# A change to a kernel

A Trainium2 kernel in raw Bass. Each change is traced through the code before it is run; then its result is given, and at the end why.

## The inputs

From the reference program:

~~~python
kernel_name = 'mk_flamingo_gated_d4_seqx_r8_b01a31'
~~~

The reference program's inputs, by name, type and shape:

~~~text
x: float32 [2, 512, 128]
ctx_768: float32 [2, 154, 96]
mask_1x1xSxS2_bk0: bool [1, 1, 512, 154]
g_xattn: float32 [4]
g_ffn: float32 [4]
L0_xattn_Wq: float32 [128, 1024]
L0_xattn_Wk: float32 [96, 1024]
L0_xattn_Wv: float32 [96, 1024]
L0_xattn_Wo: float32 [1024, 128]
L0_xattn_bo: float32 [128]
L0_ffn_weight: float32 [128, 128]
L0_ffn_bias: float32 [128]
L1_xattn_ln_gamma: float32 [128]
L1_xattn_ln_beta: float32 [128]
L1_xattn_Wq: float32 [128, 1024]
L1_xattn_Wkv: float32 [96, 2048]
L1_xattn_Wo: float32 [1024, 128]
L1_xattn_bo: float32 [128]
L1_ffn_sim_matrix: float32 [128, 16]
L1_ffn_gates: float32 [16]
L1_ffn_q_proj: float32 [16, 128, 64]
L1_ffn_k_proj: float32 [16, 128, 64]
L1_ffn_v_proj: float32 [16, 128, 64]
L1_ffn_o_proj: float32 [16, 64, 128]
L2_xattn_Wq: float32 [128, 128]
L2_xattn_Wk: float32 [128, 96]
L2_xattn_Wv: float32 [128, 96]
L2_xattn_Wo: float32 [128, 128]
L2_xattn_bo: float32 [128]
L2_ffn_shared_up: float32 [2, 64, 128]
L2_ffn_shared_down: float32 [2, 128, 64]
L2_ffn_routed_up: float32 [16, 64, 128]
L2_ffn_routed_down: float32 [16, 128, 64]
L2_ffn_router_w: float32 [16, 128]
L3_xattn_w_q: float32 [128, 128]
L3_xattn_b_q: float32 [128]
L3_xattn_w_k: float32 [96, 128]
L3_xattn_b_k: float32 [128]
L3_xattn_w_v: float32 [96, 128]
L3_xattn_b_v: float32 [128]
L3_xattn_w_o: float32 [128, 128]
L3_xattn_b_o: float32 [128]
L3_ffn_W_r: float32 [128, 128]
L3_ffn_W_k: float32 [128, 128]
L3_ffn_W_v: float32 [128, 128]
L3_ffn_mu_r: float32 [128]
L3_ffn_mu_k: float32 [128]
~~~

## The kernel

This version passes the check below. Parts that the changes do not touch are left out, as marked.

~~~python
import numpy as np
import concourse.bass as bass
from concourse import mybir
from concourse.alu_op_type import AluOpType as ALU
F32 = mybir.dt.float32
BF16 = mybir.dt.bfloat16
F16 = mybir.dt.float16
FP8 = mybir.dt.float8e4
U8 = mybir.dt.uint8
ACT = mybir.ActivationFunctionType
AX = mybir.AxisListType
P = 128
B, SEQ, C = 2, 512, 128
TILES = B * SEQ // P
TPB = SEQ // P
KEYS, KPAD = 154, 160
KREM = KPAD - P
CTX = 96
NE = 16
LN_EPS = 1e-5
LOWEST = -1e30
MASKED_ROW = 1e29
HEADS = [16, 16, 4, 16]
DIM = [64, 64, 32, 8]
UNITS = [h // 4 for h in HEADS]
UNIT0 = [TILES * sum(UNITS[:l]) for l in range(4)]
SCALE = [1.0 / float(np.sqrt(np.float32(d))) for d in DIM]
W128 = {}
W96 = {}
# ... lines 30 to 36 left out
W128_GROUPS = [
    [("ffn0T", 128), ("gamma", 1), ("beta", 1), ("wqT0", 1024), ("wo0", 1024)],
# ... lines 39 to 43 left out
NW128 = _lay(W128, [i for g in W128_GROUPS for i in g])
# ... lines 45 to 47 left out
GROUP_SHIFT = [0, 0, W128["wqT0"][0] - GROUP_AT[2], W128["wqT0"][0] + GROUP_AT[3] - GROUP_AT[2] - GROUP_AT[3]]
NW128_SB = NW128 + GROUP_SHIFT[3]
W96_ITEMS = [("ctx", B * KPAD), ("wk0", 1024), ("wv0", 1024), ("wk1", 1024), ("wv1", 1024),
             ("wk2", 128), ("wv2", 128), ("wk3", 128), ("wv3", 128)]
NW96 = _lay(W96, W96_ITEMS)
NROWS = _lay(ROWS, [("g", 8), ("bo0", C), ("bo1", C), ("bo2", C), ("bo3", C), ("ffn_bias", C), ("gates", NE)])
def build(nc, x, w128, w96, rows, mask, cf32, cbf, out):
    def sb(name, shape, dt=F32):
        return nc.alloc_sbuf_tensor(name, shape, dt)
    sems = {}
    def sem(name):
        sems[name] = nc.alloc_semaphore(name)
        return sems[name]
    X = sb("X", [P, TILES, C])
    w128_sb = sb("w128_sb", [P, NW128_SB])
    w96_sb = sb("w96_sb", [P, NW96])
    rows_sb = sb("rows_sb", [P, NROWS])
    cf_sb = sb("cf_sb", [P, P + 20])
    cb_sb = sb("cb_sb", [P, P + P + NE * P + 8 * P], BF16)
    mask_u8 = sb("mask_u8", [P, TPB, KEYS], U8)
    maskb = sb("maskb", [P, TPB, KEYS], BF16)
    tg = sb("tg", [P, 8])
    bo_tg = sb("bo_tg", [P, 4, C])
    half = sb("half", [P, 1])
    G = [sb(f"G{s}", [P, B, 16, KEYS]) for s in range(2)]
    VOM = [sb(f"VOM{s}", [P, B, 16, C]) for s in range(2)]
    VOR = [sb(f"VOR{s}", [P, B, 4, C]) for s in range(2)]
    KT = sb("KT", [P, 2, B, KPAD])
    VT = sb("VT", [P, 2, B, KPAD])
    st6 = sb("st6", [P, 2, 6])
    mv = sb("mv", [P, 2, 2])
    ve = sb("ve", [P, 2, 1])
    rstd = sb("rstd", [P, 2, 1])
    xn = sb("xn", [P, 2, C])
    xT = sb("xT", [P, 2, C])
    qT = sb("qT", [P, 2, C])
    E = sb("E", [P, 2, 4, KEYS])
    NM = sb("NM", [P, 2, 4, P])
    NR = sb("NR", [P, 2, 4, KREM])
    nm = sb("nm", [P, 2, 4])
    nmr = sb("nmr", [P, 2, 4])
    rs = sb("rs", [P, 2, 4])
    rr = sb("rr", [P, 2, 4])
    PTM = sb("PTM", [P, 2, 4, P])
    PTR = sb("PTR", [P, 2, P])
    x8 = sb("x8", [P, 2, C], FP8)
    x8b = sb("x8b", [P, 2, C], BF16)
    x8T = sb("x8T", [P, 2, C], BF16)
    w8T = sb("w8T", [P, C], BF16)
    u16 = sb("u16", [P, 2, C], F16)
    ub = sb("ub", [P, 2, C])
    YT = sb("YT", [P, B, 1 + SEQ])
    simN = sb("simN", [P, NE])
    sg = sb("sg", [P, NE])
    gt = [sb(f"gt{i}", [P, TPB, NE]) for i in range(8)]
    m8 = sb("m8", [P, TPB, 8])
    mr = sb("mr", [P, TPB, 8])
    col = [sb(f"col{i}", [P, TPB, 1]) for i in range(4)]
    T3 = sb("T3", [96, SEQ], BF16)
    t3a = sb("t3a", [NE, SEQ])
    t3b = sb("t3b", [NE, SEQ], BF16)
    q1 = sb("q1", [64, SEQ])
    k1 = sb("k1", [64, SEQ])
# ... lines 111 to 116 stand in the diff
        at += GROUP_SHIFT[max(i for i in range(4) if at >= GROUP_AT[i])]
        return w128_sb[:, at + off:at + off + (size if n is None else n)]
    def wc(name, n=None, off=0):
        at, size = W96[name]
        return w96_sb[0:CTX, at + off:at + off + (size if n is None else n)]
    at = W96["wk0"][0]
    ys, PC, PCT, ge = (w96_sb[:, at + i * 2 * SEQ:at + (i + 1) * 2 * SEQ].rearrange("p (s n) -> p s n", s=2) for i in range(4))
    def row(name):
        at, size = ROWS[name]
        return rows_sb[:, at:at + size]
    ident = cf_sb[:, 0:P]
    hm3 = cf_sb[:, P:P + 16]
    hm2 = cf_sb[:, P + 16:P + 20]
    identb = cb_sb[:, 0:P]
    causal = cb_sb[:, P:2 * P]
# ... lines 132 to 141 stand in the diff
             "f8", "f8b", "f8t_psum", "f8t_sb", "f0_psum", "f0_16", "f0_b",
             "y_psum", "y_sb", "sq", "sqs", "rns", "lg_psum", "gate", "gate_act", "rw_ready", "rwt_psum", "t3_step", "t3_ready",
             "r_psum", "ys_ready", "qkv_psum", "qkv_sb", "cs", "cmax", "cexp", "cnorm", "ct_psum", "ct_sb", "ca_psum", "cr", "adup_ready",
             "at_psum", "at_sb", "o_psum", "sim_sq", "sim_psum", "sim_ve", "sim_pw", "sim_ready", "sg_e", "sg_1", "sg_ready",
             "up_psum", "gelu_ready", "f3_a", "f3_b", "f3_rk", "f3_th", "f3_relu", "f3_k2", "f3_v", "f3_u")
    S = {n: sem(n) for n in names}
    def ln_index(phase, t, second=False):
        base = {"a0": 0, "f0": 8, "a1": 16, "f1": 32, "a2": 40, "f2": 48, "a3": 56, "f3": 64}[phase]
        return base + (2 * t + second if phase == "a1" else t)
    PHASES = ["a0", "f0", "a1", "f1", "a2", "f2", "a3", "f3"]
    def dve_ln_stats(dve, n, src):
        dve.bn_stats(st6[:, n % 2, :], src).then_inc(S["stats"], 1)
        dve.wait_ge(S["stats"], n + 1)
        dve.bn_aggr(mv[:, n % 2, :], st6[:, n % 2, :]).then_inc(S["mvs"], 1)
    def pool_ln(pool, n):
        pool.wait_ge(S["mvs"], n + 1)
        pool.tensor_scalar(ve[:, n % 2, :], mv[:, n % 2, 1:2], LN_EPS, 1.0, ALU.add, ALU.mult).then_inc(S["ves"], 1)
        pool.wait_ge(S["ves"], n + 1)
        pool.tensor_tensor(rstd[:, n % 2, :], ve[:, n % 2, :], half[:, :], ALU.pow).then_inc(S["rstds"], 1)
    def dve_ln_apply(dve, n, src, dst):
# ... lines 162 to 180 stand in the diff
            for j in range(2):
                r = slice(64 * j, 64 * j + 64)
# ... lines 183 to 190 stand in the diff
            if n >= 2 and blk % 2 == 0:
                pe.wait_ge(S["vor_sb"], n // 2)
            for b in range(B):
                for j in range(2):
                    r = slice(64 * j, 64 * j + 64)
                    wo = w(f"wo{l}", 128, 128 * blk)[r, :]
                    pe.matmul(bank[4 + 2 * j][:, b * C:(b + 1) * C], VT[r, n % 2, b, 0:P], wo, start=True, stop=True)
            for b in range(B):
                for j in range(2):
                    r = slice(64 * j, 64 * j + 64)
                    q = 32 * (2 * (blk % 2) + j)
# ... lines 202 to 235 stand in the diff
        pe.wait_ge(S["vt_sb"], n)
        if l == 2:
            pe.wait_ge(S["exps"], 2 + UNIT0[2])
            pe.wait_ge(S["ptm_sb"], UNIT0[2])
        pe.matmul(bank[0][:, 0:B * KPAD], wc(f"wk{l}"), wc("ctx"), start=True, stop=True)
        pe.matmul(bank[1][:, 0:B * KPAD], wc(f"wv{l}"), wc("ctx"), start=True, stop=True).then_inc(S["kv_psum"], 1)
        pe.wait_ge(S["vt_sb"], n + 1)
        pe.wait_ge(S["km_sb"], l - 1)
        for b in range(B):
            for g in range(UNITS[l]):
                k = KM0[l] + b * UNITS[l] + g
                pe.wait_ge(S["vom_sb"], 16 + k)
                pe.wait_ge(S["vor_sb"], 8 + k)
                wom = ge_wo(4 * g, 4)
                pe.matmul(bank[2][:, :], VT[:, n % 2, b, 0:P], wom, start=True, stop=True)
                for j in range(4):
                    mm = pe.matmul(bank[3][32 * j:32 * j + 32, 0:C], VT[:, n % 2, b, P:KPAD], ge_wo(4 * g + j, 1), start=True, stop=True)
                mm.then_inc(S["vo_psum"], 1)
    KM0 = [0, 0, 0, 2]
    def ge_wo(h, n):
        buf = (ys, PC, PCT, ge)[h // 4]
        return buf[:, 0, (h % 4) * C:(h % 4 + n) * C]
    def act_pre1(act, l):
        n = KV0[l]
        act.wait_ge(S["kv_psum"], n + 1)
        bias = w("bk3") if l == 3 else 0.0
        act.activation(KT[:, n % 2, :, :], bank[0][:, 0:B * KPAD].rearrange("p (b k) -> p b k", b=B), ACT.Identity,
                       bias=bias).then_inc(S["kt_sb"], 1)
    def dve_pre1(dve, l):
        n = KV0[l]
        hm = hm2 if l == 2 else hm3
        dve.wait_ge(S["kv_psum"], n + 1)
        vsrc = bank[1][:, 0:B * KPAD].rearrange("p (b k) -> p b k", b=B)
        if l == 3:
            dve.tensor_scalar(VT[:, n % 2, :, :], vsrc, w("bv3"), None, ALU.add).then_inc(S["vt_sb"], 1)
        else:
            dve.tensor_copy(VT[:, n % 2, :, :], vsrc).then_inc(S["vt_sb"], 1)
        for g in range(UNITS[l]):
            last = dve.tensor_tensor(ge_wo(4 * g, 4).rearrange("p (h c) -> p h c", h=4),
                                     w(f"wo{l}").unsqueeze(1).to_broadcast([P, 4, C]),
                                     hm[:, 4 * g:4 * g + 4].unsqueeze(2).to_broadcast([P, 4, C]), ALU.mult)
        last.then_inc(S["km_sb"], 1)
        dve.wait_ge(S["kt_sb"], n + 1)
        for b in range(B):
            last = dve.tensor_tensor(G[l % 2][:, b, 0:HEADS[l], :],
                                     KT[:, n % 2, b, 0:KEYS].unsqueeze(1).to_broadcast([P, HEADS[l], KEYS]),
                                     hm.unsqueeze(2).to_broadcast([P, HEADS[l], KEYS]), ALU.mult)
        last.then_inc(S["g_sb"], 1)
        for b in range(B):
            for g in range(UNITS[l]):
                k = KM0[l] + b * UNITS[l] + g
                dve.wait_ge(S["vo_psum"], 16 + k + 1)
                dve.tensor_copy(VOM[l % 2][:, b, 4 * g:4 * g + 4, :], bank[2][:, :].rearrange("p (h c) -> p h c", h=4)).then_inc(S["vom_sb"], 1)
                dve.tensor_copy(VOR[l % 2][:, b, g, :], bank[3][:, 0:C]).then_inc(S["vor_sb"], 1)
    def sview(u):
        return [bank[2 * (u % 2) + i] for i in range(2)]
    def pe_scores(pe, l, t, g):
        u = UNIT0[l] + UNITS[l] * t + g
        a = TILES * l + t
        pe.wait_ge(S["exps"], u + 1)
        if g == 0:
            pe.wait_ge(S["q_sb"] if l >= 2 else S["xt_sb"], (a + 1) if l < 2 else (a - 2 * TILES + 1))
            if t == 0:
                pe.wait_ge(S["g_sb"], KV0[l + 1])
                if l == 1:
                    pe.wait_ge(S["mask_ready"], 1)
        lhs = (qT if l >= 2 else xT)[:, t % 2, :]
        for i in range(2):
            dst = sview(u)[i][:, 0:2 * KEYS]
            h = 4 * g + 2 * i
            mm = pe.matmul(dst, lhs, G[l % 2][:, t // TPB, h:h + 2, :], start=True, stop=(l != 1))
            if l == 1:
                mm = pe.matmul(dst, identb, maskb[:, t % TPB, :].unsqueeze(1).to_broadcast([P, 2, KEYS]),
                               start=False, stop=True)
        mm.then_inc(S["scores"], 1)
    def dve_max(dve, l, t, g):
# ... lines 312 to 314 left out
        for i in range(2):
            last = dve.tensor_reduce((nmr if l == 1 else nm)[:, u % 2, 2 * i:2 * i + 2],
                                     sview(u)[i][:, 0:2 * KEYS].rearrange("p (h k) -> p h k", h=2), AX.X, ALU.max, negate=True)
        if l == 1:
            last.then_inc(S["rawmax"], 1)
            dve.wait_ge(S["rawmax"], u - UNIT0[1] + 1)
            last = dve.tensor_scalar(nm[:, u % 2, :], nmr[:, u % 2, :], MASKED_ROW, None, ALU.min)
        last.then_inc(S["negmax"], 1)
    def act_exp(act, l, t, g):
# ... lines 324 to 327 left out
        for j in range(4):
            a = act.activation(E[:, u % 2, j, 0:KEYS], sview(u)[j // 2][:, (j % 2) * KEYS:(j % 2 + 1) * KEYS], ACT.Exp,
                               bias=nm[:, u % 2, j:j + 1], accum_out=rs[:, u % 2, j:j + 1])
        a.then_inc(S["exps"], 1)
    def dve_norm(dve, l, t, g):
        u = UNIT0[l] + UNITS[l] * t + g
        dve.wait_ge(S["exps"], u + 3)
        dve.reciprocal(rr[:, u % 2, :], rs[:, u % 2, :]).then_inc(S["recips"], 1)
# ... lines 336 to 338 left out
        dve.tensor_tensor(NM[:, u % 2, :, :], E[:, u % 2, :, 0:P], r.to_broadcast([P, 4, P]), ALU.mult)
        dve.tensor_tensor(NR[:, u % 2, :, 0:KEYS - P], E[:, u % 2, :, P:KEYS], r.to_broadcast([P, 4, KEYS - P]), ALU.mult).then_inc(S["probs"], 1)
# ... lines 341 to 348 left out
    def act_ptm(act, l, t, g):
# ... lines 350 to 352 left out
        act.activation(PTM[:, u % 2, :, :], bank[4][:, :].rearrange("p (j q) -> p j q", j=4), ACT.Copy).then_inc(S["ptm_sb"], 1)
# ... lines 354 to 358 left out
    def pe_pv(pe, l, t, g):
# ... lines 360 to 369 left out
        for j in range(4):
            pe.matmul(o, PTM[:, u % 2, j, :], VOM[l % 2][:, t // TPB, 4 * g + j, :], start=(g == 0 and j == 0), stop=False)
        pe.matmul(o, PTR[:, u % 2, :], VOR[l % 2][:, t // TPB, g, :], start=False, stop=(g == UNITS[l] - 1)).then_inc(S["pv"], 1)
    XUPD = [0, 16, 26, 36]
    XDONE = {"a0": 10, "f0": 18, "a1": 26, "f1": 28, "a2": 36, "f2": 38, "a3": 46}
    def pool_xbias(pool, l, t):
        n = ln_index(f"a{l}", t)
        pool.wait_ge(S["lnout"], n + 1)
        if l == 0 and t == 0:
            pool.wait_ge(S["botg_ready"], 4)
        pool.tensor_tensor(X[:, t, :], X[:, t, :], bo_tg[:, l, :], ALU.add).then_inc(S["xbias"], 1)
    def dve_xupd(dve, l, t):
# ... lines 382 to 384 left out
        dve.scalar_tensor_tensor(X[:, t, :], bank[7][:, 0:C], tg[:, l:l + 1], X[:, t, :],
                                 ALU.mult, ALU.add).then_inc(S["xupd"], 1)
# ... lines 387 to 392 left out
    def dve_a_stats(dve, l, t):
        if xready(l, t):
            dve.wait_ge(S["xupd"], xready(l, t))
        elif t == 0:
# ... lines 397 to 424 left out
    def act_xT(act, l, t):
# ... lines 426 to 430 left out
        elif a - 2 * TILES >= 2:
            act.wait_ge(S["q_psum"], a - 2 * TILES - 1)
        src = bank[6][:, 0:P]
        if l == 1:
            act.activation(xT[:, t % 2, :], src, ACT.Identity, bias=w("beta"), scale=w("gamma")).then_inc(S["xt_sb"], 1)
        else:
            act.activation(xT[:, t % 2, :], src, ACT.Copy).then_inc(S["xt_sb"], 1)
# ... lines 438 to 442 left out
    def act_q(act, l, t):
# ... lines 444 to 450 left out
        if l == 3:
            act.activation(qT[:, t % 2, :], src, ACT.Identity, bias=bq_s[:, :], scale=SCALE[l]).then_inc(S["q_sb"], 1)
        else:
            act.activation(qT[:, t % 2, :], src, ACT.Copy, scale=SCALE[l]).then_inc(S["q_sb"], 1)
# ... lines 455 to 501 left out
    def dve_f0(dve):
        for t in range(TILES):
# ... lines 504 to 508 left out
            dve.tensor_copy(x8[:, t % 2, :], xn[:, t % 2, :], saturate=False).then_inc(S["f8"], 1)
# ... lines 510 to 516 left out
    def dve_f0_out(dve, t):
# ... lines 518 to 520 left out
        dve.tensor_tensor(ub[:, t % 2, :], u16[:, t % 2, :], row("ffn_bias"), ALU.add).then_inc(S["f0_b"], 1)
        dve.wait_ge(S["f0_b"], t + 1)
        dve.scalar_tensor_tensor(X[:, t, :], ub[:, t % 2, :], tg[:, 4:5], X[:, t, :], ALU.mult, ALU.add).then_inc(S["xupd"], 1)
    f0T = [bank[i][:, 0:64].bitcast(BF16) for i in range(2)]
    def pe_f0(pe):
        pe.wait_ge(S["w8_ready"], 1)
        pe.wait_ge(S["exps"], 2 + UNIT0[1])
        for t in range(TILES):
# ... lines 529 to 535 left out
            pe.matmul(bank[2 + t % 2][:, 0:C], x8T[:, t % 2, :], w8T[:, :], start=True, stop=True).then_inc(S["f0_psum"], 1)
    def act_f0(act):
        for t in range(TILES):
# ... lines 539 to 541 left out
            act.activation(x8T[:, t % 2, :], f0T[t % 2], ACT.Copy).then_inc(S["f8t_sb"], 1)
# ... lines 543 to 564 left out
    def act_y(act, f, b):
        for i in range(TPB):
# ... lines 567 to 574 left out
            act.activation(YT[:, b, 1 + i * P:1 + (i + 1) * P], bank[6 + t % 2][:, 0:P], ACT.Copy).then_inc(S["y_sb"], 1)
# ... lines 576 to 609 left out
    def pool_f1_norm(pool, b):
        pool.wait_ge(S["sq"], TPB * (b + 1))
        pool.tensor_scalar(sse[:, b, :, 0], ss[:, b, :, 0], 1e-24, 1.0, ALU.max, ALU.mult).then_inc(S["sqs"], 1)
# ... lines 613 to 615 left out
    def dve_gate1(dve, b):
        step = [13 * b]
        def link(ins):
            step[0] += 1
            ins.then_inc(S["gate"], 1)
            dve.wait_ge(S["gate"], step[0])
        dve.wait_ge(S["lg_psum"], b + 1)
        dve.wait_ge(S["rns"], b + 1)
        dve.wait_ge(S["sg_ready"], 1)
        lgp = bank[0][:, 0:TPB * NE].rearrange("p (t e) -> p t e", t=TPB)
        lg, ex, rp, fb, hard, wgt = (gt[i][:, :, :] for i in range(6))
        link(dve.tensor_tensor(gt[6][:, :, :], lgp, rn[:, b, :, :].to_broadcast([P, TPB, NE]), ALU.mult))
        link(dve.tensor_tensor(lg, gt[6][:, :, :], sg[:, :].unsqueeze(1).to_broadcast([P, TPB, NE]), ALU.subtract))
        link(dve.tensor_scalar(gt[6][:, :, :], lg, 0.0, None, ALU.max))
        for i in range(TPB):
            last = dve.max(m8[:, i, :], gt[0][:, i, :])
        link(last)
        link(dve.tensor_copy(mr[:, :, 0:2], m8[:, :, 0:2]))
        for i in range(TPB):
            last = dve.match_replace(gt[2][:, i, :], mr[:, i, :], gt[0][:, i, :], -3e38)
        link(last)
        link(dve.tensor_scalar(col[0][:, :, :], m8[:, :, 0:1], 0.0, None, ALU.is_le))
        link(dve.tensor_scalar(fb, rp, -1e38, None, ALU.is_lt))
        link(dve.tensor_tensor(rp, fb, col[0][:, :, :].to_broadcast([P, TPB, NE]), ALU.mult))
        link(dve.tensor_scalar(hard, lg, 0.0, None, ALU.is_gt))
        link(dve.tensor_tensor(fb, rp, hard, ALU.add))
        dve.wait_ge(S["gate_act"], b + 1)
        link(dve.tensor_tensor(wgt, fb, ex, ALU.mult))
        link(dve.tensor_reduce(col[1][:, :, 0], wgt, AX.X, ALU.add))
        dve.reciprocal(col[2][:, :, :], col[1][:, :, :]).then_inc(S["cr"], 1)
        dve.wait_ge(S["cr"], 5 * b + 1)
        dve.tensor_tensor(gt[7][:, :, :], wgt, col[2][:, :, :].to_broadcast([P, TPB, NE]), ALU.mult).then_inc(S["rw_ready"], 1)
    def act_gate1(act, b):
        act.wait_ge(S["gate"], 13 * b + 3)
        act.activation(gt[1][:, :, :], gt[6][:, :, :], ACT.Exp).then_inc(S["gate_act"], 1)
# ... lines 651 to 671 left out
    def dve_f1_ys(dve, b):
        for e in range(NE):
# ... lines 674 to 677 left out
            dve.tensor_tensor(ys[:, e % 2, :], YT[:, b, 1:], rbank(r)[:, :], ALU.mult).then_inc(S["ys_ready"], 1)
        dve.wait_ge(S["qkv_psum"], NE * (b + 1))
        dve.tensor_scalar(q1[:, :], bank[4][0:64, :], 0.125, None, ALU.mult)
# ... lines 681 to 707 left out
    def dve_f1_attn(dve, b):
        for i in range(TPB):
# ... lines 710 to 713 left out
            dve.reciprocal(col[2][:, i, :], col[1][:, i, :]).then_inc(S["cr"], 1)
# ... lines 715 to 718 left out
            dve.tensor_scalar(adup[:, :, :], bank[7][:, 0:64].unsqueeze(1).to_broadcast([P, 2, 64]), col[2][:, i, :], None,
                              ALU.mult).then_inc(S["adup_ready"], 1)
    def act_f1_attn(act, b):
        for i in range(TPB):
# ... lines 723 to 726 left out
            act.activation(PC[:, k % 2, 0:(i + 1) * P], bank[0][:, 0:(i + 1) * P], ACT.Exp, bias=col[3][:, i, :],
# ... lines 728 to 731 left out
            act.activation(PCT[:, k % 2, 0:(i + 1) * P], bank[1][:, 0:(i + 1) * P], ACT.Copy).then_inc(S["ct_sb"], 1)
            act.wait_ge(S["at_psum"], k + 1)
            act.activation(aT[:, i * P:(i + 1) * P], bank[6][:, 0:P], ACT.Copy).then_inc(S["at_sb"], 1)
# ... lines 735 to 749 left out
    def dve_f1_out(dve, b):
        for e in range(8):
# ... lines 752 to 757 left out
            dve.tensor_tensor(ys[:, e % 2, :], aT[:, :], rbank(r)[:, :], ALU.mult).then_inc(S["ys_ready"], 1)
        dve.wait_ge(S["o_psum"], 8 * (b + 1))
        dve_xupd_batch(dve, b, 5)
    def dve_xupd_batch(dve, b, gate, src=5):
        dve.scalar_tensor_tensor(X[:, TPB * b:TPB * (b + 1), :], bank[src][:, :].rearrange("p (t c) -> p t c", t=TPB),
                                 tg[:, gate:gate + 1], X[:, TPB * b:TPB * (b + 1), :], ALU.mult, ALU.add).then_inc(S["xupd"], 1)
    def dve_gate2(dve, b):
        m = 2 + b
        step = [26 + 6 * b]
        def link(ins):
            step[0] += 1
            ins.then_inc(S["gate"], 1)
            dve.wait_ge(S["gate"], step[0])
# ... lines 771 to 775 left out
        link(dve.tensor_reduce(col[1][:, :, 0], gt[1][:, :, :], AX.X, ALU.add))
        dve.reciprocal(col[2][:, :, :], col[1][:, :, :]).then_inc(S["cr"], 1)
        dve.wait_ge(S["cr"], 10 + b + 1)
        link(dve.tensor_tensor(gt[2][:, :, :], gt[1][:, :, :], col[2][:, :, :].to_broadcast([P, TPB, NE]), ALU.mult))
        for i in range(TPB):
            last = dve.max(m8[:, i, :], gt[2][:, i, :])
        link(last)
        link(dve.tensor_copy(mr[:, :, 0:4], m8[:, :, 0:4]))
        for i in range(TPB):
            last = dve.match_replace(gt[3][:, i, :], mr[:, i, :], gt[2][:, i, :], 0.0)
        last.then_inc(S["cnorm"], 1)
        dve.wait_ge(S["cnorm"], b + 1)
        dve.tensor_tensor(gt[7][:, :, :], gt[2][:, :, :], gt[3][:, :, :], ALU.subtract).then_inc(S["rw_ready"], 1)
    def act_gate2(act, b):
        act.wait_ge(S["gate"], 26 + 6 * b + 2)
        act.activation(gt[1][:, :, :], gt[0][:, :, :], ACT.Exp).then_inc(S["gate_act"], 1)
# ... lines 792 to 817 left out
                pe_select(pe, R2 + 8 * b + k, sel2[:, k, :], 2 + b + 1)
            down(k)
    def act_f2(act, b):
        for k in range(NUP):
            n = NUP * b + k
            act.wait_ge(S["up_psum"], n + 1)
            if n >= 2:
                p = n - 2
                if p % NUP == 0:
                    act.wait_ge(S["o_psum"], 16 + p + 1)
                else:
                    act.wait_ge(S["ys_ready"], R2 + 8 * (p // NUP) + p % NUP)
            act.activation(ge[:, n % 2, :], bank[6 + n % 2][:, :], ACT.Gelu).then_inc(S["gelu_ready"], 1)
    def dve_f2(dve, b):
        for k in range(1, NUP):
            r = R2 + 8 * b + k - 1
            dve.wait_ge(S["r_psum"], r + 1)
            dve.wait_ge(S["gelu_ready"], NUP * b + k + 1)
            q = 8 * b + k - 1
            if q >= 2:
                dve.wait_ge(S["o_psum"], 16 + NUP * ((q - 2) // 8) + (q - 2) % 8 + 2)
            dve.tensor_tensor(ys[:, q % 2, :], ge[:, (NUP * b + k) % 2, :], rbank(r)[:, :], ALU.mult).then_inc(S["ys_ready"], 1)
        dve.wait_ge(S["o_psum"], 16 + NUP * (b + 1))
        dve_xupd_batch(dve, b, 6)
    omr = sb("omr", [P, 2])
    def dve_f3_mix(dve, b):
        dve.wait_ge(S["y_sb"], 2 * TILES + TPB * (b + 1))
        if b >= 1:
            dve.wait_ge(S["f3_rk"], b)
        dve.tensor_scalar(PC[:, 0, :], YT[:, b, 0:SEQ], omr[:, 0:1], None, ALU.mult)
        dve.tensor_scalar(PC[:, 1, :], YT[:, b, 0:SEQ], omr[:, 1:2], None, ALU.mult).then_inc(S["f3_a"], 1)
        dve.wait_ge(S["f3_a"], b + 1)
        dve.scalar_tensor_tensor(ys[:, 0, :], YT[:, b, 1:], w("muR"), PC[:, 0, :], ALU.mult, ALU.add)
        dve.scalar_tensor_tensor(ys[:, 1, :], YT[:, b, 1:], w("muK"), PC[:, 1, :], ALU.mult, ALU.add).then_inc(S["f3_b"], 1)
    def pe_f3(pe, b):
        pe.wait_ge(S["f3_b"], b + 1)
        if b >= 1:
            pe.wait_ge(S["f3_relu"], b)
        pe.matmul(bank[0][:, :], w("wk"), ys[:, 1, :], start=True, stop=True)
        for i in range(TPB):
            mm = pe.matmul(bank[1][:, i * C:(i + 1) * C], ys[:, 0, i * P:(i + 1) * P], w("wr"), start=True, stop=True)
        mm.then_inc(S["f3_rk"], 1)
        pe.wait_ge(S["f3_k2"], b + 1)
        if b >= 1:
            pe.wait_ge(S["f3_u"], b)
        for i in range(TPB):
            mm = pe.matmul(bank[2][:, i * C:(i + 1) * C], ge[:, 1, i * P:(i + 1) * P], w("wv"), start=True, stop=True)
        mm.then_inc(S["f3_v"], 1)
    def act_f3(act, b):
        act.wait_ge(S["f3_rk"], b + 1)
        if b >= 1:
            act.wait_ge(S["f3_k2"], b)
        act.activation(ge[:, 0, :], bank[0][:, :], ACT.Relu)
        if b >= 1:
            act.wait_ge(S["f3_u"], b)
        act.activation(PCT[:, 0, :], bank[1][:, :], ACT.Tanh, scale=0.5).then_inc(S["f3_relu"], 1)
    def dve_f3_out(dve, b):
        dve.wait_ge(S["f3_relu"], b + 1)
        if b >= 1:
            dve.wait_ge(S["f3_v"], b)
        dve.tensor_tensor(ge[:, 1, :], ge[:, 0, :], ge[:, 0, :], ALU.mult).then_inc(S["f3_k2"], 1)
        dve.wait_ge(S["f3_v"], b + 1)
        dve.scalar_tensor_tensor(PCT[:, 1, :], PCT[:, 0, :], 1.0, bank[2][:, :], ALU.add, ALU.mult).then_inc(S["f3_u"], 1)
# ... lines 881 to 901 stand in the diff
            load(2)
            for b in range(B):
                sp.wait_ge(S["xupd"], XDONE["a3"] + b + 1)
                sp.dma_start(out.rearrange("b (t p) c -> p (b t) c", p=P)[:, TPB * b:TPB * (b + 1), :],
                             X[:, TPB * b:TPB * (b + 1), :]).then_inc(out_done, 16)
            sp.wait_ge(out_done, 16 * B)
        @block.gpsimd
        def _(pool):
            pool.memset(half[:, :], -0.5)
            pool.memset(half4[:, :], -0.5)
            pool.memset(NR[:, :, :, :], 0.0)
            pool.memset(T3[:, :], 0.0)
            pool.memset(YT[:, :, 0:1], 0.0)
            pool.memset(mr[:, :, :], 3e38).then_inc(S["setup_pool"], 1)
            pool.wait_ge(S["setup_pool"], 1)
            attention(0, pool, "pool")
            for t in range(TILES):
                pool_ln(pool, ln_index("f0", t))
            attention(1, pool, "pool")
            pool.wait_ge(S["sim_psum"], 1)
            pool.wait_ge(S["sim_ve"], 1)
            pool.tensor_tensor(simN[:, :], wt[2][:, 0:NE], wt[3][:, 0:NE], ALU.pow).then_inc(S["sim_pw"], 1)
            for b in range(B):
                for i in range(TPB):
                    pool_ln(pool, ln_index("f1", TPB * b + i))
                pool_f1_norm(pool, b)
            attention(2, pool, "pool")
            for b in range(B):
                for i in range(TPB):
                    pool_ln(pool, ln_index("f2", TPB * b + i))
            attention(3, pool, "pool")
            for b in range(B):
                for i in range(TPB):
                    pool_ln(pool, ln_index("f3", TPB * b + i))
        @block.scalar
# ... lines 937 to 951 stand in the diff
            attention(1, act, "act")
            for b in range(B):
                act_y(act, "f1", b)
                act_gate1(act, b)
                act_f1_attn(act, b)
            act_pre1(act, 2)
            act_pre1(act, 3)
            attention(2, act, "act")
            for b in range(B):
                act_y(act, "f2", b)
                act_gate2(act, b)
                act_f2(act, b)
            attention(3, act, "act")
            for b in range(B):
                act_y(act, "f3", b)
# ... lines 967 to 1004 stand in the diff
            dve.wait_ge(in_w[2], 16)
            dve.tensor_tensor(wt[1][:, 0:NE], w("sim"), w("sim"), ALU.mult).then_inc(S["sim_sq"], 1)
            dve.memset(wt[0][:, :], 1.0).then_inc(S["sim_sq"], 1)
            dve.wait_ge(S["sim_psum"], 1)
            dve.memset(wt[3][:, 0:NE], -0.5)
            dve.tensor_scalar(wt[2][:, 0:NE], bank[0][:, 0:NE], 1e-24, None, ALU.max).then_inc(S["sim_ve"], 1)
            dve.wait_ge(S["sim_pw"], 1)
            dve.tensor_tensor(simN[:, :], simN[:, :], w("sim"), ALU.mult).then_inc(S["sim_ready"], 1)
            for b in range(B):
                dve_y(dve, "f1", b)
                dve_gate1(dve, b)
                dve_t3(dve, b, R1 * b)
                dve_f1_ys(dve, b)
                dve_f1_attn(dve, b)
                dve_f1_out(dve, b)
            dve.wait_ge(in_w[3], 16)
            dve.memset(mr[:, :, :], -1.0)
            dve.tensor_scalar(omr[:, 0:1], w("muR"), -1.0, 1.0, ALU.mult, ALU.add)
            dve.tensor_scalar(omr[:, 1:2], w("muK"), -1.0, 1.0, ALU.mult, ALU.add)
            dve.tensor_scalar(bq_s[:, :], w("bq3"), SCALE[3], None, ALU.mult)
            dve_pre1(dve, 2)
            dve_pre1(dve, 3)
            attention(2, dve, "dve")
            for b in range(B):
                dve_y(dve, "f2", b)
                dve_gate2(dve, b)
                dve_t3(dve, 2 + b, R2 + 8 * b)
                dve_f2(dve, b)
            attention(3, dve, "dve")
            for b in range(B):
                dve_y(dve, "f3", b)
                dve_f3_mix(dve, b)
                dve_f3_out(dve, b)
        @block.tensor
        def _(pe):
# ... lines 1040 to 1047 stand in the diff
            attention(1, pe, "pe")
            pe.wait_ge(S["sim_sq"], 2)
            pe.matmul(bank[0][:, 0:NE], wt[0][:, :], wt[1][:, 0:NE], start=True, stop=True).then_inc(S["sim_psum"], 1)
            pe.wait_ge(S["sim_ready"], 1)
            for b in range(B):
                pe_y(pe, "f1", b)
                pe_logits(pe, "f1", b, simN[:, :])
                pe_rwT(pe, b)
                pe_f1_qkv(pe, b)
                for i in range(TPB):
                    pe_f1_scores(pe, b, i)
                    pe_f1_rest(pe, b, i)
                pe_f1_out(pe, b)
            pe_pre1(pe, 2)
            pe_pre1(pe, 3)
            attention(2, pe, "pe")
            for b in range(B):
                pe_y(pe, "f2", b)
                pe_logits(pe, "f2", b, w("router"))
                pe_rwT(pe, 2 + b)
                pe_f2(pe, b)
            attention(3, pe, "pe")
            for b in range(B):
                pe_y(pe, "f3", b)
                pe_f3(pe, b)
def layout(i):
    f = lambda k: np.asarray(i[k])
    w64 = lambda a: a.reshape(8, 128, a.shape[1]).transpose(1, 0, 2).reshape(128, -1)
    up = np.concatenate([f("L2_ffn_shared_up"), f("L2_ffn_routed_up")]).reshape(18 * 64, C)
    down = np.concatenate([f("L2_ffn_shared_down"), f("L2_ffn_routed_down")]).transpose(0, 2, 1).reshape(18 * 64, C)
    colv = lambda k: f(k).reshape(P, 1)
    parts = {
        "wqT0": w64(f("L0_xattn_Wq").T), "wo0": w64(f("L0_xattn_Wo")), "ffn0T": f("L0_ffn_weight").T,
        "gamma": colv("L1_xattn_ln_gamma"), "beta": colv("L1_xattn_ln_beta"),
        "wqT1": w64(f("L1_xattn_Wq").T), "wo1": w64(f("L1_xattn_Wo")),
        "sim": f("L1_ffn_sim_matrix"),
        "qk": np.concatenate([f("L1_ffn_q_proj"), f("L1_ffn_k_proj")], 2).transpose(1, 0, 2).reshape(C, -1),
        "v": f("L1_ffn_v_proj").transpose(1, 0, 2).reshape(C, -1),
        "o": w64(f("L1_ffn_o_proj").reshape(1024, C)),
        "wq2": f("L2_xattn_Wq").T, "wo2": f("L2_xattn_Wo").T,
        "wq3": f("L3_xattn_w_q"), "wo3": f("L3_xattn_w_o"),
        "bq3": colv("L3_xattn_b_q"), "bk3": colv("L3_xattn_b_k"), "bv3": colv("L3_xattn_b_v"),
        "muR": colv("L3_ffn_mu_r"), "muK": colv("L3_ffn_mu_k"),
        "router": f("L2_ffn_router_w").T, "up": up.T,
        "down": down.reshape(9, 128, C).transpose(1, 0, 2).reshape(128, -1),
        "wr": f("L3_ffn_W_r").T, "wk": f("L3_ffn_W_k").T, "wv": f("L3_ffn_W_v").T,
    }
    w128 = np.concatenate([parts[n] for n in W128], 1)
    ctx = np.zeros((B, KPAD, CTX), np.float32)
    ctx[:, :KEYS] = f("ctx_768")
    wkv = f("L1_xattn_Wkv")
    c96 = {"ctx": ctx.transpose(2, 0, 1).reshape(CTX, -1), "wk0": f("L0_xattn_Wk"), "wv0": f("L0_xattn_Wv"),
           "wk1": wkv[:, :1024], "wv1": wkv[:, 1024:], "wk2": f("L2_xattn_Wk").T, "wv2": f("L2_xattn_Wv").T,
           "wk3": f("L3_xattn_w_k"), "wv3": f("L3_xattn_w_v")}
    w96 = np.concatenate([c96[n] for n in W96], 1)
    rows = np.concatenate([f("g_xattn"), f("g_ffn"), f("L0_xattn_bo"), f("L1_xattn_bo"), f("L2_xattn_bo"),
                           f("L3_xattn_b_o"), f("L0_ffn_bias"), f("L1_ffn_gates")]).reshape(1, -1)
    mask = f("mask_1x1xSxS2_bk0")[0, 0]
    return {"x": f("x"), "w128": w128, "w96": w96, "rows": rows, "mask": mask, **constants()}
def constants():
    r = np.arange(P)
    cf = np.zeros((P, P + 20), np.float32)
    cf[:, :P] = np.eye(P)
# ... lines 1111 to 1114 left out
    cb[:, P:2 * P] = np.where(r[None, :] > r[:, None], LOWEST, 0.0)
# ... lines 1116 to 1120 left out
    return {"cf32": cf, "cbf": (cb.view(np.uint32) >> 16).astype(np.uint16)}
# ... lines 1122 to 1132 left out
~~~

## The check

Each version is built for the chip and then run in the instruction-level simulator with its race detector on. The run must end, and the outputs must be finite and agree with the reference within bounds. A version can fail by a data race, a semaphore race, a deadlock, NaN or inf, wrong values, a read of memory that it has not written, or a refusal by the build. The simulator fills memory that was never written with NaN and refuses most reads of bytes that still belong to an earlier tile. The race detector takes semaphore waits and drains, with what follows from them, as order. Queue order serves between TensorE's matmuls and transposes, except in the row-tile case below; on another engine it does not order a compute instruction's write after an earlier compute instruction's read, whatever the distance. It also counts as data races, when nothing orders them, two engines on one PSUM bank and 32-partition quadrant, reads included; two matmuls from different row tiles of one tiling mode into one bank and quadrant; and two Pool instructions in which different Q7 cores both read or both write the same 16 partitions, the cores being counted from each operand's start partition. A wait on an engine's compute instruction covers its earlier compute instructions. Most reads of SBUF or PSUM bytes last written under another tensor's name are refused, padding included.

## Change 1, to the kernel above

~~~diff
--- before.py
+++ after.py
@@ -111,6 +111,9 @@
     v1 = sb("v1", [P, TPB, 64])
     aT = sb("aT", [P, SEQ])
     adup = sb("adup", [P, 2, 64])
+    tgh = sb("tgh", [P, 1])
+    wt = [sb(f"wt{i}", [P, C]) for i in range(4)]
+    wf = [sb(f"wf{i}", [P, C], FP8) for i in range(2)]
     bank = [nc.alloc_psum_tensor(f"bank{i}", [P, 512], F32) for i in range(8)]
     def w(name, n=None, off=0):
         at, size = W128[name]
@@ -132,10 +135,10 @@
     sel1 = cb_sb[0:96, 2 * P:2 * P + NE * P].rearrange("p (e m) -> p e m", e=NE)
     sel2 = cb_sb[0:96, 2 * P + NE * P:].rearrange("p (e m) -> p e m", e=8)
     in_x, in_rows, in_c, in_mask = (sem(n) for n in ("in_x", "in_rows", "in_c", "in_mask"))
-    in_96 = [sem(f"in_96{i}") for i in range(2)]
+    in_96 = [sem(f"in_96{i}") for i in range(4)]
     in_w = [sem(f"in_w{i}") for i in range(4)]
     out_done = sem("out_done")
-    names = ("setup_pool", "mask_ready", "tgh_ready", "tg_ready", "botg_ready", "w8_step", "w8_ready",
+    names = ("warm_ready", "setup_pool", "mask_ready", "tgh_ready", "tg_ready", "botg_ready", "w8_step", "w8_ready",
              "kv_psum", "kt_sb", "vt_sb", "g_psum", "g_sb", "vo_psum", "vom_sb", "vor_sb", "km_sb",
              "stats", "mvs", "ves", "rstds", "lnout", "xt_psum", "xt_sb", "q_psum", "q_sb",
              "scores", "rawmax", "negmax", "exps", "recips", "probs", "pt_psum", "ptm_sb", "ptr_sb", "pv", "xbias", "xupd",
@@ -162,19 +165,31 @@
         dve.wait_ge(S["rstds"], n + 1)
         dve.tensor_scalar(dst, src, mv[:, n % 2, 0:1], rstd[:, n % 2, :], ALU.subtract, ALU.mult).then_inc(S["lnout"], 1)
     KV0 = [0, 8, 16, 17, 18]
-    def pe_pre16(pe, l):
-        def kv(blk):
-            n = KV0[l] + blk
+    WARM, WARM2 = 12, 2
+    warm = sb("warm", [P, 512], BF16)
+    HEAD2 = 8
+    def pe_pre16(pe):
+        def kv(n):
+            l, blk = divmod(n, HEAD2)
             if n >= 1:
                 pe.wait_ge(S["kt_sb"], n)
                 pe.wait_ge(S["vt_sb"], n)
+            if blk % 4 == 0:
+                pe.wait_ge(in_96[n // 4], 16 * (3 if n == 0 else 2))
             pe.matmul(bank[0][:, 0:B * KPAD], wc(f"wk{l}", 128, 128 * blk), wc("ctx"), start=True, stop=True)
             pe.matmul(bank[1][:, 0:B * KPAD], wc(f"wv{l}", 128, 128 * blk), wc("ctx"), start=True, stop=True).then_inc(S["kv_psum"], 1)
-        pe.wait_ge(in_96[l], 16)
+        pe.wait_ge(S["warm_ready"], 1)
+        for i in range(WARM):
+            pe.matmul(bank[7][:, :], warm[:, 0:P], warm[:, :], start=True, stop=True)
         kv(0)
-        pe.wait_ge(in_w[l], 16)
-        for blk in range(8):
-            n = KV0[l] + blk
+        for i in range(WARM2):
+            pe.matmul(bank[7][:, :], warm[:, 0:P], warm[:, :], start=True, stop=True)
+        for n in range(2 * HEAD2):
+            l, blk = divmod(n, HEAD2)
+            if l == 0 and blk % 4 == 0:
+                pe.wait_ge(in_w[0], 32 * (blk // 4 + 1))
+            elif blk == 0:
+                pe.wait_ge(in_w[1], 16)
             pe.wait_ge(S["kt_sb"], n + 1)
             if n >= 1:
                 pe.wait_ge(S["g_sb"], n)
@@ -183,8 +198,8 @@
                 mm = pe.matmul(bank[2 + j][:, 0:B * KEYS], w(f"wqT{l}", 128, 128 * blk)[r, :], KT[r, n % 2, :, 0:KEYS],
                                start=True, stop=True)
             mm.then_inc(S["g_psum"], 1)
-            if blk + 1 < 8:
-                kv(blk + 1)
+            if n + 1 < 2 * HEAD2:
+                kv(n + 1)
             pe.wait_ge(S["vt_sb"], n + 1)
             if n >= 1:
                 pe.wait_ge(S["vom_sb"], n)
@@ -202,34 +217,77 @@
                     mm = pe.matmul(bank[5 + 2 * j][q:q + 32, b * C:(b + 1) * C], VT[r, n % 2, b, P:KPAD],
                                    w(f"wo{l}", 128, 128 * blk)[r, :], start=True, stop=True)
             mm.then_inc(S["vo_psum"], 1)
-    def act_pre16(act, l):
-        for blk in range(8):
-            n = KV0[l] + blk
+    def act_pre16(act):
+        def kt(n):
             act.wait_ge(S["kv_psum"], n + 1)
             if n >= 2:
                 act.wait_ge(S["g_psum"], n - 1)
-            act.activation(KT[:, n % 2, :, :], bank[0][:, 0:B * KPAD].rearrange("p (b k) -> p b k", b=B), ACT.Copy, scale=SCALE[l]).then_inc(S["kt_sb"], 1)
+            act.activation(KT[:, n % 2, :, :], bank[0][:, 0:B * KPAD].rearrange("p (b k) -> p b k", b=B), ACT.Copy,
+                           scale=SCALE[n // HEAD2]).then_inc(S["kt_sb"], 1)
+        kt(0)
+        for n in range(2 * HEAD2):
+            l, blk = divmod(n, HEAD2)
             act.wait_ge(S["g_psum"], n + 1)
             for j in range(2):
-                a = act.activation(G[l % 2][:, :, 2 * blk + j, :], bank[2 + j][:, 0:B * KEYS].rearrange("p (b k) -> p b k", b=B), ACT.Copy)
+                a = act.activation(G[l][:, :, 2 * blk + j, :], bank[2 + j][:, 0:B * KEYS].rearrange("p (b k) -> p b k", b=B), ACT.Copy)
             a.then_inc(S["g_sb"], 1)
+            if n + 1 < 2 * HEAD2:
+                kt(n + 1)
+            if n == 2:
+                act.wait_ge(in_rows, 16)
+                act.activation(tg[:, :], row("g"), ACT.Tanh).then_inc(S["tg_ready"], 1)
+                act.activation(sg[:, :], row("gates"), ACT.Exp, scale=-1.0).then_inc(S["sg_e"], 1)
             if blk % 2:
                 act.wait_ge(S["vo_psum"], n + 1)
                 for h in range(4):
                     r = slice(32 * h, 32 * h + 32)
-                    last = act.activation(VOR[l % 2][r, :, blk // 2, :], bank[5 + 2 * (h % 2)][r, 0:B * C].rearrange("p (b c) -> p b c", b=B), ACT.Copy)
+                    last = act.activation(VOR[l][r, :, blk // 2, :], bank[5 + 2 * (h % 2)][r, 0:B * C].rearrange("p (b c) -> p b c", b=B), ACT.Copy)
                 last.then_inc(S["vor_sb"], 1)
-    def dve_pre16(dve, l):
-        for blk in range(8):
-            n = KV0[l] + blk
+    def dve_setup(dve):
+        dve.wait_ge(in_mask, 16)
+        dve.tensor_scalar(maskb[:, :, :], mask_u8[:, :, :], -LOWEST, LOWEST, ALU.mult, ALU.add).then_inc(S["mask_ready"], 1)
+        dve.wait_ge(S["tg_ready"], 1)
+        for l in range(4):
+            dve.tensor_scalar(bo_tg[:, l, :], row(f"bo{l}"), tg[:, l:l + 1], None, ALU.mult).then_inc(S["botg_ready"], 1)
+        dve.tensor_scalar(tgh[:, :], tg[:, 7:8], 0.5, None, ALU.mult).then_inc(S["tgh_ready"], 1)
+        dve.wait_ge(S["sg_e"], 1)
+        dve.tensor_scalar(wt[2][:, 0:NE], sg[:, :], 1.0, None, ALU.add).then_inc(S["sg_1"], 1)
+        dve.wait_ge(S["sg_1"], 1)
+        dve.reciprocal(sg[:, :], wt[2][:, 0:NE]).then_inc(S["sg_ready"], 1)
+        w8 = [0]
+        def step(ins):
+            w8[0] += 1
+            ins.then_inc(S["w8_step"], 1)
+            dve.wait_ge(S["w8_step"], w8[0])
+        dve.wait_ge(in_w[0], 80)
+        step(dve.tensor_scalar(wt[0][:, :], w("ffn0T"), 240.0, -240.0, ALU.min, ALU.max))
+        step(dve.tensor_copy(wf[0][:, :], wt[0][:, :], saturate=False))
+        step(dve.tensor_scalar(wt[0][:, :], w("ffn0T"), 448.0, -448.0, ALU.min, ALU.max))
+        step(dve.tensor_scalar(wt[1][:, :], wt[0][:, :], 0.5, None, ALU.mult))
+        step(dve.tensor_copy(wf[1][:, :], wt[1][:, :], saturate=False))
+        step(dve.tensor_tensor(wt[1][:, :], wt[0][:, :], wt[0][:, :], ALU.mult))
+        step(dve.tensor_scalar(wt[1][:, :], wt[1][:, :], 240.0 * 240.0, None, ALU.is_gt))
+        step(dve.scalar_tensor_tensor(wt[0][:, :], wf[1][:, :], 2.0, wt[1][:, :], ALU.mult, ALU.mult))
+        step(dve.tensor_scalar(wt[1][:, :], wt[1][:, :], -1.0, 1.0, ALU.mult, ALU.add))
+        step(dve.tensor_tensor(wt[1][:, :], wf[0][:, :], wt[1][:, :], ALU.mult))
+        dve.tensor_tensor(w8T[:, :], wt[0][:, :], wt[1][:, :], ALU.add).then_inc(S["w8_ready"], 1)
+    def dve_pre16(dve):
+        def vt(n):
             dve.wait_ge(S["kv_psum"], n + 1)
             if n >= 2:
                 dve.wait_ge(S["vo_psum"], n - 1)
             dve.tensor_copy(VT[:, n % 2, :, :], bank[1][:, 0:B * KPAD].rearrange("p (b k) -> p b k", b=B)).then_inc(S["vt_sb"], 1)
+        vt(0)
+        for n in range(2 * HEAD2):
+            l, blk = divmod(n, HEAD2)
+            if n + 1 < 2 * HEAD2:
+                vt(n + 1)
             dve.wait_ge(S["vo_psum"], n + 1)
             for j in range(2):
-                last = dve.tensor_copy(VOM[l % 2][:, :, 2 * blk + j, :], bank[4 + 2 * j][:, 0:B * C].rearrange("p (b c) -> p b c", b=B))
+                last = dve.tensor_copy(VOM[l][:, :, 2 * blk + j, :], bank[4 + 2 * j][:, 0:B * C].rearrange("p (b c) -> p b c", b=B))
             last.then_inc(S["vom_sb"], 1)
+            if n == 5:
+                dve_setup(dve)
     def pe_pre1(pe, l):
         n = KV0[l]
         pe.wait_ge(S["kt_sb"], n)
@@ -881,21 +939,29 @@
         dve.wait_ge(S["f3_u"], b + 1)
         dve.scalar_tensor_tensor(X[:, TPB * b:TPB * (b + 1), :], PCT[:, 1, :].rearrange("p (t c) -> p t c", t=TPB),
                                  tgh[:, :], X[:, TPB * b:TPB * (b + 1), :], ALU.mult, ALU.add).then_inc(S["xupd"], 1)
-    tgh = sb("tgh", [P, 1])
-    wt = [sb(f"wt{i}", [P, C]) for i in range(4)]
-    wf = [sb(f"wf{i}", [P, C], FP8) for i in range(2)]
     with nc.Block() as block:
         @block.sync
         def _(sp):
             def load(i):
                 at, to, shift = GROUP_AT[i], GROUP_AT[i + 1], GROUP_SHIFT[i]
                 sp.dma_start(w128_sb[:, at + shift:to + shift], w128[:, at:to]).then_inc(in_w[i], 16)
-            first = W96["wk1"][0]
-            sp.dma_start(w96_sb[0:CTX, 0:first], w96[:, 0:first]).then_inc(in_96[0], 16)
-            load(0)
-            sp.dma_start(w96_sb[0:CTX, first:], w96[:, first:]).then_inc(in_96[1], 16)
+            def load96(i, *spans):
+                for lo, n in spans:
+                    sp.dma_start(w96_sb[0:CTX, lo:lo + n], w96[:, lo:lo + n]).then_inc(in_96[i], 16)
+            k0, v0, k1_, v1_, rest = (W96[n][0] for n in ("wk0", "wv0", "wk1", "wv1", "wk2"))
+            load96(0, (0, k0), (k0, 512), (v0, 512))
+            for i in range(2):
+                for name in ("wqT0", "wo0"):
+                    lo = W128[name][0] + 512 * i
+                    sp.dma_start(w128_sb[:, lo:lo + 512], w128[:, lo:lo + 512]).then_inc(in_w[0], 16)
+                if i == 0:
+                    load96(1, (k0 + 512, 512), (v0 + 512, 512))
+            load96(2, (k1_, 512), (v1_, 512))
+            load(1)
+            load96(3, (k1_ + 512, 512), (v1_ + 512, NW96 - v1_ - 512))
+            sp.dma_start(w128_sb[:, 0:W128["wqT0"][0]], w128[:, 0:W128["wqT0"][0]]).then_inc(in_w[0], 16)
             sp.dma_start(X[:, :, :], x.rearrange("b (t p) c -> p (b t) c", p=P)).then_inc(in_x, 16)
-            load(1)
+            sp.dma_start(cb_sb[:, :], cbf.bitcast(BF16)).then_inc(in_c, 16)
             load(3)
             sp.wait_ge(S["g_psum"], 16)
             sp.wait_ge(S["vo_psum"], 16)
@@ -937,15 +1003,10 @@
         def _(act):
             act.dma_start(rows_sb[:, :], rows.to_broadcast([P, NROWS])).then_inc(in_rows, 16)
             act.dma_start(cf_sb[:, :], cf32).then_inc(in_c, 16)
-            act.dma_start(cb_sb[:, :], cbf.bitcast(BF16)).then_inc(in_c, 16)
             act.dma_start(mask_u8[:, :, :], mask.rearrange("(t p) k -> p t k", p=P)).then_inc(in_mask, 16)
             act.sem_inc(S["exps"], 2)
             act.sem_inc(S["ptm_sb"], 2)
-            act.wait_ge(in_rows, 16)
-            act.activation(tg[:, :], row("g"), ACT.Tanh).then_inc(S["tg_ready"], 1)
-            act.activation(sg[:, :], row("gates"), ACT.Exp, scale=-1.0).then_inc(S["sg_e"], 1)
-            act_pre16(act, 0)
-            act_pre16(act, 1)
+            act_pre16(act)
             act.wait_ge(S["setup_pool"], 1)
             attention(0, act, "act")
             act_f0(act)
@@ -967,38 +1028,11 @@
                 act_f3(act, b)
         @block.vector
         def _(dve):
+            dve.memset(warm[:, :], 0.0).then_inc(S["warm_ready"], 1)
             dve.sem_inc(S["ptr_sb"], 2)
             dve.sem_inc(S["xupd"], 2)
-            dve.wait_ge(in_mask, 16)
-            dve.tensor_scalar(maskb[:, :, :], mask_u8[:, :, :], -LOWEST, LOWEST, ALU.mult, ALU.add).then_inc(S["mask_ready"], 1)
-            dve.wait_ge(S["tg_ready"], 1)
-            for l in range(4):
-                dve.tensor_scalar(bo_tg[:, l, :], row(f"bo{l}"), tg[:, l:l + 1], None, ALU.mult).then_inc(S["botg_ready"], 1)
-            dve.tensor_scalar(tgh[:, :], tg[:, 7:8], 0.5, None, ALU.mult).then_inc(S["tgh_ready"], 1)
-            dve.wait_ge(S["sg_e"], 1)
-            dve.tensor_scalar(wt[2][:, 0:NE], sg[:, :], 1.0, None, ALU.add).then_inc(S["sg_1"], 1)
-            dve.wait_ge(S["sg_1"], 1)
-            dve.reciprocal(sg[:, :], wt[2][:, 0:NE]).then_inc(S["sg_ready"], 1)
-            w8 = [0]
-            def step(ins):
-                w8[0] += 1
-                ins.then_inc(S["w8_step"], 1)
-                dve.wait_ge(S["w8_step"], w8[0])
-            dve.wait_ge(in_w[0], 16)
-            step(dve.tensor_scalar(wt[0][:, :], w("ffn0T"), 240.0, -240.0, ALU.min, ALU.max))
-            step(dve.tensor_copy(wf[0][:, :], wt[0][:, :], saturate=False))
-            step(dve.tensor_scalar(wt[0][:, :], w("ffn0T"), 448.0, -448.0, ALU.min, ALU.max))
-            step(dve.tensor_scalar(wt[1][:, :], wt[0][:, :], 0.5, None, ALU.mult))
-            step(dve.tensor_copy(wf[1][:, :], wt[1][:, :], saturate=False))
-            step(dve.tensor_tensor(wt[1][:, :], wt[0][:, :], wt[0][:, :], ALU.mult))
-            step(dve.tensor_scalar(wt[1][:, :], wt[1][:, :], 240.0 * 240.0, None, ALU.is_gt))
-            step(dve.scalar_tensor_tensor(wt[0][:, :], wf[1][:, :], 2.0, wt[1][:, :], ALU.mult, ALU.mult))
-            step(dve.tensor_scalar(wt[1][:, :], wt[1][:, :], -1.0, 1.0, ALU.mult, ALU.add))
-            step(dve.tensor_tensor(wt[1][:, :], wf[0][:, :], wt[1][:, :], ALU.mult))
-            dve.tensor_tensor(w8T[:, :], wt[0][:, :], wt[1][:, :], ALU.add).then_inc(S["w8_ready"], 1)
-            dve_pre16(dve, 0)
+            dve_pre16(dve)
             dve.wait_ge(S["setup_pool"], 1)
-            dve_pre16(dve, 1)
             attention(0, dve, "dve")
             dve_f0(dve)
             attention(1, dve, "dve")
@@ -1040,8 +1074,7 @@
             pe.sem_inc(S["pt_psum"], 2)
             pe.sem_inc(S["pv"], 2)
             pe.sem_inc(S["xt_psum"], 2)
-            pe_pre16(pe, 0)
-            pe_pre16(pe, 1)
+            pe_pre16(pe)
             pe.wait_ge(in_c, 32)
             attention(0, pe, "pe")
             pe_f0(pe)
~~~

### Trace

1. The hunks, in order.
 - `tgh`, `wt`, `wf` are allocated earlier, under the same names and shapes.
 - `in_96` grows to four semaphores; `warm_ready` is added.
 - `pe_pre16` becomes one loop over n = 0..15. It adds 12 + 2 warm matmuls into bank[7], a new buffer `warm` [128, 512] BF16, and new waits on `in_96[n // 4]` and `in_w[0]`.
 - `act_pre16` merges both layers, runs `kt(n + 1)` ahead, and takes in the `tg`/`sg` activations at n == 2.
 - `dve_setup` takes over the setup code; `dve_pre16` merges both layers, runs `vt(n + 1)` ahead, and calls the setup at n == 5.
 - The sync loads are cut into pieces: `in_96[0..3]` and `in_w[0]` receive several DMAs each, and `cb_sb` moves to the sync queue.
 - Scalar, vector and tensor streams call the merged functions.

2. New buffer `warm`. It is written by `dve.memset(warm[:, :], 0.0).then_inc(S["warm_ready"], 1)` and read after `pe.wait_ge(S["warm_ready"], 1)`. Stationary is 128 columns, moving 512 columns, output 512 fp32, which is exactly one bank. BF16 operands in SBUF and an fp32 PSUM output are legal. The growth is 1 KiB per partition. Closed by the wait.

3. Do the warm matmuls collide in bank[7]? The next writer is `bank[5 + 2 * j]` with j = 1, also TensorE and later in its queue. The first reader is ACT's VOR copy after `act.wait_ge(S["vo_psum"], n + 1)` at n = 1, and the increment sits on a later matmul. The warm matmuls use all 128 rows, not a row tile of the 64-row mode. With `start=True` on both sides, no stale sum enters.

4. Pipeline of KT and bank[0]. n = 0: PE kv(0) raises kv_psum to 1; ACT `kt(0)` needs 1 and sets kt_sb 1; PE's G matmuls set g_psum 1. PE kv(1) needs kt_sb 1 and vt_sb 1. ACT then copies G, sets g_sb 1, and `kt(1)` needs kv_psum 2. n = 1: PE needs kt_sb 2, g_sb 1. n = 2: `kt(2)` needs g_psum 1 before rewriting KT slot 0, whose reader was block 0. Last trip: n = 15 issues no `kt(16)`. No circular wait, and slots are released by g_psum.

5. Could the DVE run-ahead deadlock? `vt(0)` needs kv_psum 1. At n = 0, `vt(1)` needs kv_psum 2, issued by PE before vo(0), so nothing in PE waits on VOM yet. vo(0) needs vt_sb 1. At n = 1, `vt(2)` needs kv_psum 3 and vo_psum 1; PE's kv(2) precedes vo(1) and needs vt_sb 2, already given. vo(1) needs vom_sb 1, given at DVE's trip 0. For n = 7 to 8 the same numbers run on, G[0] to G[1], VOM[0] to VOM[1], `divmod` giving l = 1, blk = 0. ACT at odd blk waits vo_psum n + 1 after `kt(n + 1)`; PE's kv(n + 1) comes before vo(n), so that wait is reached. It holds.

6. Setup at DVE n == 5. It waits on in_mask, tg_ready (ACT at n == 2, after in_rows), sg_e and `in_w[0]` at 80. The sync engine issues all of these loads with no compute wait before them, and ACT's n == 2 does not need DVE's trip 5. So DVE is only delayed. `wt[2]`, `sg`, `tgh` and `bo_tg` keep their waits.

7. Layer-1 gamma/beta now arrive with the fifth `in_w[0]` DMA. Do ACT's later reads follow it? DVE waits for 80, then w8_ready; `pe_f0` waits w8_ready, and ACT's layer-1 work follows PE's f0 output. The full-total wait of 80 closes it.

8. `in_96` counts. `load96(0, ...)` has three spans: 48, and PE waits 16 * 3 at n = 0. `in_96[1]`, `[2]`, `[3]` have two spans each: 32, waited 16 * 2 at n = 4, 8, 12. Spans: wk0 columns 0–511 and 512–1023 and the same for wv0; wk1 and wv1 likewise, the last span running to NW96. Four blocks of 128 fill 512. Each wait is for the full total of its semaphore, so no partial count can satisfy it.

9. `in_w[0]` counts. The sync engine issues, in order: wqT0 first half, wo0 first half, wqT0 second half, wo0 second half, and finally the columns before wqT0, all with `.then_inc(in_w[0], 16)`. The total is 80. PE waits `pe.wait_ge(in_w[0], 32 * (blk // 4 + 1))`, which is 32 at n = 0 and 64 at n = 4; only DVE's 80 is a full total. Is anything between the second and third of these DMAs holding the third back? Between them stand only `load96(1, ...)` issues. No `sp.wait_ge` appears before `sp.wait_ge(S["g_psum"], 16)`. All five may be in flight together.

10. Does the shared sync queue order them? The Trainium skill's DMA page states that completion is not FIFO per issuing engine, that a DMA's increment of 16 is made of pieces from engines finishing independently, and that two in-flight DMAs on one semaphore can satisfy an intermediate count before the earlier one has landed. It asks for one semaphore per in-flight slot. So 32 can be reached with pieces of, say, wqT0's second half, while wo0's first half is still moving. The wait at n = 0 can be met by different increments. The wait at 64 has the same defect with the fifth DMA.

11. Does another wait close it? Before the n = 0 reads of `wqT0` PE waits on warm_ready, `in_96[0]`, `in_w[0]` and kt_sb. kt_sb derives from kv_psum, which depends on the w96 loads only. Nothing else covers the w128 halves. The consequence would be a racing read of wqT0 or wo0, but the ambiguous wait itself is the prior fault.

12. `in_c`: cf_sb from scalar and cb_sb from sync give 32, and `pe.wait_ge(in_c, 32)` is the full total. `load(1)` and `load(3)` have own semaphores, so `pe.wait_ge(in_w[1], 16)` is exact. `load(2)` keeps its g_psum and vo_psum waits at 16, by which time the reads of wqT0/wo0 are complete. Sound.

13. Weighing: the pipelines, slots and setup order hold, and no build rule seems broken. The partial waits 32 and 64 on `in_w[0]`, with five unordered DMAs in flight, do not depend on timing to be ambiguous. The data race on w128_sb follows from it and ranks second. The forecast is a semaphore race report on `in_w[0]`.

Verdict before the run: it fails with a semaphore race (chance of passing: 8 in 100).

### Result

The version failed with a semaphore race.

~~~text
SemaphoreRace: PE (I-4652) waits for semaphore $108 in_w0 >= 32, which can be met by SP (I-55) (incremented it to 16), SP (I-56) (incremented it to 32) and also by SP (I-60) (incremented it to 64), SP (I-66) (incremented it to 80): on hardware the wait may pass after either.
~~~

## Trying a fix

Steps 9 and 10 found this. The named wait is PE's 32 on `in_w0`; SP's I-55 and I-56 are the first halves, I-60 the fourth load, I-66 the fifth. Each group of loads needs its own semaphore, including the one behind the wait for 64.

~~~diff
--- before.py
+++ after.py
@@ -138,4 +138,5 @@
     in_96 = [sem(f"in_96{i}") for i in range(4)]
     in_w = [sem(f"in_w{i}") for i in range(4)]
+    in_half = [sem(f"in_half{i}") for i in range(2)]
     out_done = sem("out_done")
     names = ("warm_ready", "setup_pool", "mask_ready", "tgh_ready", "tg_ready", "botg_ready", "w8_step", "w8_ready",
@@ -188,5 +189,5 @@
             l, blk = divmod(n, HEAD2)
             if l == 0 and blk % 4 == 0:
-                pe.wait_ge(in_w[0], 32 * (blk // 4 + 1))
+                pe.wait_ge(in_half[blk // 4], 32)
             elif blk == 0:
                 pe.wait_ge(in_w[1], 16)
@@ -260,5 +261,5 @@
             ins.then_inc(S["w8_step"], 1)
             dve.wait_ge(S["w8_step"], w8[0])
-        dve.wait_ge(in_w[0], 80)
+        dve.wait_ge(in_w[0], 16)
         step(dve.tensor_scalar(wt[0][:, :], w("ffn0T"), 240.0, -240.0, ALU.min, ALU.max))
         step(dve.tensor_copy(wf[0][:, :], wt[0][:, :], saturate=False))
@@ -954,5 +955,5 @@
                 for name in ("wqT0", "wo0"):
                     lo = W128[name][0] + 512 * i
-                    sp.dma_start(w128_sb[:, lo:lo + 512], w128[:, lo:lo + 512]).then_inc(in_w[0], 16)
+                    sp.dma_start(w128_sb[:, lo:lo + 512], w128[:, lo:lo + 512]).then_inc(in_half[i], 16)
                 if i == 0:
                     load96(1, (k0 + 512, 512), (v0 + 512, 512))
~~~

Each half semaphore receives exactly two DMAs and is awaited at 32, its full total; `in_w[0]` receives one and is awaited at 16, which still covers ffn0T, gamma and beta. `load(2)` stays behind both half waits through `g_psum` and `vo_psum`. Two more semaphores fit unless the left-out lines take very many. A fault hidden behind the first report, in the merged loops or left-out lines, is the main risk, and a modest one. Chance of passing: 87 in 100.

The patched version passed the check.

The pass confirms that the partial counts on `in_w[0]` were the reported fault; it does not time or isolate the hunks, and the patched version was not run on a chip. The patch cures the fault: both PE waits now ask for a full total, and DVE's 16 covers the one DMA it reads. It costs two semaphores and gives up no overlap and no part of the split. A wait for 80 in PE would also do, but would hold block 0 for the later pieces.

## Why change 1 failed

The deciding rule is on the Trainium skill's DMA page: completion is not FIFO per issuing engine, and DMAs in flight on one semaphore can together satisfy a partial count before the earlier ones have landed. Before the change, `load(0)` was a single DMA, waited at its full 16.

On a chip, the failing version is exposed too: PE could read `w128_sb` before its half has landed (not run).

The trace in hindsight. The forecast was right. Steps 9 and 10 decided it, and step 11 ruled out a covering wait.

One false step: step 6, "The sync engine issues all of these loads". `mask_u8` and `rows_sb` are loaded by `act.dma_start`, ahead of ACT's first wait; sync issues only the `in_w[0]` ones. Its conclusion, that DVE is merely delayed, survives.

The race on `w128_sb` that step 13 ranked second was not reported; the patched version removes its cause.

To carry over. When one load is split into several DMAs on the same semaphore, check each increment that a wait does not count: it must be ordered after the wait, or after the increments that the wait counts. Where neither holds, wait for the full total or give the load another semaphore. One issuing queue does not give that order.
